# A change to a kernel

A Trainium2 kernel in raw Bass. Each change is traced through the code before it is run; then its result is given, and at the end why.

## The inputs

From the reference program:

~~~python
kernel_name = 'mk_decoder_preln_d2_seqx_r4_00a3cb'
~~~

The reference program's inputs, by name, type and shape:

~~~text
x: float32 [4, 512, 256]
ctx_1024: float32 [4, 1024, 256]
L0_attn_Wq: float32 [256, 256]
L0_attn_bq: float32 [256]
L0_attn_Wk: float32 [256, 256]
L0_attn_bk: float32 [256]
L0_attn_Wv: float32 [256, 256]
L0_attn_bv: float32 [256]
L0_xattn_gamma_media: float32 [256]
L0_xattn_beta_media: float32 [256]
L0_xattn_gamma_lat: float32 [256]
L0_xattn_beta_lat: float32 [256]
L0_xattn_Wq: float32 [256, 1024]
L0_xattn_bq: float32 [1024]
L0_xattn_Wkv: float32 [256, 2048]
L0_xattn_bkv: float32 [2048]
L0_xattn_Wo: float32 [1024, 256]
L0_xattn_bo: float32 [256]
L0_ffn_w1: float32 [1024, 256]
L0_ffn_conv_w: float32 [1024, 1, 3]
L0_ffn_conv_b: float32 [1024]
L0_ffn_w2: float32 [256, 1024]
L1_attn_Wq: float32 [256, 256]
L1_attn_bq: float32 [256]
L1_attn_Wk: float32 [256, 256]
L1_attn_bk: float32 [256]
L1_attn_Wv: float32 [256, 256]
L1_attn_bv: float32 [256]
L1_attn_Wo: float32 [256, 256]
L1_attn_bo: float32 [256]
L1_xattn_Wq: float32 [256, 256]
L1_xattn_bq: float32 [256]
L1_xattn_Wk: float32 [256, 256]
L1_xattn_bk: float32 [256]
L1_xattn_Wv: float32 [256, 256]
L1_xattn_bv: float32 [256]
L1_xattn_Wo: float32 [256, 256]
L1_xattn_bo: float32 [256]
L1_ffn_Wg: float32 [256, 8]
L1_ffn_bg: float32 [8]
L1_ffn_W1: float32 [8, 256, 256]
L1_ffn_b1: float32 [8, 256]
L1_ffn_W2: float32 [8, 256, 256]
L1_ffn_b2: float32 [8, 256]
~~~

## The kernel

This version passes the check below. Parts that the changes do not touch are left out, as marked.

~~~python
import concourse.bass as bass
import numpy as np
from concourse import mybir
from contextlib import ExitStack
F32 = mybir.dt.float32
F16 = mybir.dt.float16
BF16 = mybir.dt.bfloat16
ALU = mybir.AluOpType
ACT = mybir.ActivationFunctionType
AX = mybir.AxisListType
B, S, D = 4, 512, 256
NCTX = 1024
# ... lines 13 to 59 left out
        self.sem = ctx.enter_context(nc.semaphore(name))
        self.per_batch, self.credit = per_batch, credit
    def at(self, b, n):
        return b * self.per_batch + n + self.credit
class Order:
    def __init__(self, eng, sem):
        self.eng, self.sem, self.n = eng, sem, 0
# ... lines 67 to 69 left out
    def wait(self, lag=0):
# ... lines 71 to 74 left out
def decoder(nc, x_dram, ctx_dram, ctxT_dram, w_dram, moe_in, tern_in, col_in, row_in, b2_in, mask_in,
            rope_q_in, rope_k_in, ident_in, ident16_in, out):
    c_ = ExitStack()
    with c_:
        def sb(name, shape, dt=F32):
            return c_.enter_context(nc.sbuf_tensor(name, shape, dt))
        def sig(name, per_batch=0, credit=0):
            return Signal(nc, c_, name, per_batch, credit)
# ... lines 83 to 94 left out
        rope_q = sb("rope_q", [P, 2, S])
# ... lines 96 to 185 left out
        dq = lay.pair([DC, S])
# ... lines 187 to 191 left out
        rt = lay.take([2, 2, S])
# ... lines 193 to 215 left out
        ps = c_.enter_context(nc.psum_tensor("ps", [P, 8, 512], F32))
# ... lines 217 to 251 left out
        g_scale, g_scaled = sig("g_scale", NT), sig("g_scaled", NT)
        g_t, g_quant, gq_t, gq_done = sig("g_t", NT), sig("g_quant", NT), sig("gq_t", NT), sig("gq_done", NT)
        f_mm, f_added = sig("f_mm", NT), sig("f_added", NT)
        lq_mm, lq_hi, lq_lo = sig("lq_mm", 4), sig("lq_hi", 4), sig("lq_lo", 4)
        cr_hi, cr_lo = sig("cr_hi", DC), sig("cr_lo", DC)
        kp_mm, kp_table, kp_raw, kp_mul, kp_sum = (sig("kp_mm", 8), sig("kp_table", 4), sig("kp_raw", 4), sig("kp_mul", 4),
# ... lines 258 to 263 stand in the diff
        sh_in = sig("sh_in", 2 * GROUPS * 16)
        b_mm, b_exp, pv_mm = sig("b_mm", 192), sig("b_exp", 192), sig("pv_mm", 8 * 48)
        o_copied = sig("o_copied", 2 * GROUPS)
        lx_mm, lx_added = sig("lx_mm", 2 * NT), sig("lx_added", 2 * NT)
        r_logits, r_onehot, r_oT, r_mT, r_b2 = (sig("r_logits", 1), sig("r_onehot", 1), sig("r_oT", 1),
# ... lines 269 to 276 left out
        def C(name, i=0):
            return col[:, bass.ds(COL[name] + i, 1)]
# ... lines 279 to 302 left out
        class Mode:
# ... lines 304 to 328 left out
            def upto(self, t):
                return min(self.n_scores, self.per_group + LEAD + t)
            def part(self, a):
                g_, r = divmod(a, self.per_group)
                pp, r = divmod(r, NT * self.nch)
# ... lines 334 to 340 stand in the diff
        @block.sync
        def _(sp):
            def load_context(t):
                sp.dma_start(ctx_tok, ctx_dram[bass.ds(t, 1)].rearrange("b (i p) d -> p (b i) d", p=P)).then_inc(c_in.sem, 16)
            sp.sem_inc(x_out.sem, 1)
# ... lines 346 to 356 left out
            for dst, src in [(rope_q, rope_q_in), (rope_k, rope_k_in)]:
# ... lines 358 to 363 left out
            def transpose_hi(b, n, s_, later):
# ... lines 365 to 367 left out
                sp.dma_start_transpose(xpT[s_][0], xq[s_][0]).then_inc(th_in[s_].sem, 16)
            def transpose_lo(b, n, s_):
                sp.wait_ge(s_lo.sem, s_lo.at(b, n + 1))
                sp.dma_start_transpose(xpT[s_][1], xq[s_][1]).then_inc(tl_in[s_].sem, 16)
            for b in range(B):
# ... lines 373 to 377 left out
                for it in range(NTI // 2 - 1):
                    for s_ in range(2):
                        transpose_hi(b, 2 * it + 2 + s_, s_, True)
                        transpose_lo(b, 2 * it + 2 + s_, s_)
# ... lines 382 to 384 left out
                def stack_keys(m_, p_):
                    c, jj = divmod(p_, 4)
                    n = (S, NCTX)[m_]
                    for copy, part in enumerate((0, 0, 1)):
# ... lines 389 to 392 left out
                sp.wait_ge(lq_lo.sem, lq_lo.at(b, 1))
                for p_ in range(2, 4):
                    stack_keys(0, p_)
                sp.wait_ge(lq_lo.sem, lq_lo.at(b, 3))
# ... lines 397 to 426 left out
        def _(pool):
# ... lines 428 to 436 left out
            def key_sum(b, j):
                if j < 2:
                    pool.wait_ge(kp_table.sem, kp_table.at(b, 2 * j + 2))
                else:
                    pool.wait_ge(kp_mul.sem, kp_mul.at(b, 2 * j - 2))
                nc.gpsimd.tensor_tensor(kr[j][:, 0, :], kr[j][:, 0, :], kr[j][:, 1, :], ALU.add).then_inc(kp_sum.sem, 1)
            def key_lo(b, j):
                c, t0 = j // 2, 512 * (j % 2)
                nc.gpsimd.tensor_tensor(dk[1][:, c, t0:t0 + 512], kr[j][:, 0, :], dk[0][:, c, t0:t0 + 512], ALU.subtract)\
                  .then_inc(kp_lo.sem, 1)
            def later_keys(b, j):
                c, t0 = j // 2, 512 * (j % 2)
                for s_ in range(2):
                    pool.wait_ge(kp_raw.sem, kp_raw.at(b, 2 * (j - 2) + s_ + 1))
                    nc.gpsimd.tensor_tensor(kr[j][:, s_, :], kr[j][:, s_, :], rope_k[:, s_, t0:t0 + 512], ALU.mult).then_inc(kp_mul.sem, 1)
                key_sum(b, j)
                pool.wait_ge(kp_sum.sem, kp_sum.at(b, j + 1))
                nc.gpsimd.tensor_copy(dk[0][:, c, t0:t0 + 512], kr[j][:, 0, :]).then_inc(kp_later_hi.sem, 1)
# ... lines 455 to 462 stand in the diff
                pool.wait_ge(rp_hi.sem, rp_hi.at(b, 2))
                nc.gpsimd.tensor_tensor(dq[1][:, 1, :], r_[:, 0, :], dq[0][:, 1, :], ALU.subtract).then_inc(rp_lo.sem, 1)
            def split_context(b):
                pool.wait_ge(craw_in.sem, craw_in.at(b, 16))
                pool.wait_ge(sl_free.sem, sl_free.at(b, 1))
                for c in range(DC):
                    nc.gpsimd.tensor_copy(crT[0][:, c, :], craw[:, c, :]).then_inc(cr_hi.sem, 1)
                for c in range(DC):
                    pool.wait_ge(cr_hi.sem, cr_hi.at(b, c + 1))
                    nc.gpsimd.tensor_tensor(crT[1][:, c, :], craw[:, c, :], crT[0][:, c, :], ALU.subtract).then_inc(cr_lo.sem, 1)
            def split_experts(b):
                pool.wait_ge(raw_in.sem, raw_in.at(b, 32))
                for k in range(2 * NE):
# ... lines 476 to 479 left out
                    nc.gpsimd.tensor_tensor(ew[:, k, 1, :], raw[k], ew[:, k, 0, :], ALU.subtract).then_inc(ew_lo.sem, 1)
# ... lines 481 to 521 left out
        def _(pe):
            mm = nc.tensor.matmul
            def product(out_, pairs):
                last, n = None, len(pairs)
                for k, ((lh, ll), (rh, rl_)) in enumerate(pairs):
# ... lines 527 to 530 left out
            def first_product(b, k, out_, pairs, y_left, hi_=y_hi, lo_=y_lo):
                for c, ((lh, ll), (rh, rl_)) in enumerate(pairs):
# ... lines 533 to 535 left out
                for c, ((lh, ll), (rh, rl_)) in enumerate(pairs):
# ... lines 537 to 856 left out
            def self_value(b, i):
                if i == 0:
                    pe.wait_ge(lq_lo.sem, lq_lo.at(b, 2 * DC))
# ... lines 860 to 863 left out
            def cross_value(b, i):
                if i == 0:
                    pe.wait_ge(kp_raw.sem, kp_raw.at(b, 4))
                elif i % 2 == 0:
# ... lines 868 to 872 left out
            def key_product(b, j, parts=(0, 1)):
                m, t0 = j // 2, 512 * (j % 2)
                for s_ in parts:
                    if j >= 2 and j + s_ > 2:
                        pe.wait_ge(kp_raw.sem, kp_raw.at(b, 2 * (j - 2) + s_))
                    last = product(ps[:, KEY_BANK[j][s_], :], [(W(("ck", "cks")[s_], c, P * m, P),
                                                                both(crT, slice(None), c, slice(t0, t0 + 512))) for c in range(DC)])
                    last.then_inc(kp_mm.sem, 1)
# ... lines 881 to 885 left out
            def select_k(b, m_, p_):
                if p_ % 4 == 0:
                    split, n = ((lq_lo, 2 * (p_ // 4) + 1), (kp_lo, 1 + 2 * (p_ // 4)))[m_]
                    pe.wait_ge(split.sem, split.at(b, n))
                if p_:
                    pe.wait_ge(k_st.sem, k_st.at(b, 2 * m_ + p_))
# ... lines 892 to 898 stand in the diff
                last.then_inc(sel_mm.sem, 1)
            def select_q(b, m_, p_):
                if p_ % 4 == 0:
                    split, n = ((lq_lo, 2 * (p_ // 4) + 2), (rp_lo, 1 + p_ // 4))[m_]
                    pe.wait_ge(split.sem, split.at(b, n))
                if p_:
                    pe.wait_ge(q_st.sem, q_st.at(b, LH // 2 * m_ + p_))
                elif m_:
                    pe.wait_ge(kp_table.sem, kp_table.at(b, 4))
                select(ps[:, 5 + m_, :], dq, 2, p_, 0).then_inc(sel_mm.sem, 1)
            def between_self(b, a):
                if a == 1:
                    self_product(b, 3)
                elif a in SELF_SELECT:
                    if a == SELF_SELECT[0]:
                        select_k(b, 0, 1)
                    select_q(b, 0, SELF_SELECT.index(a) + 1)
                elif a in SELF_VALUE:
# ... lines 917 to 923 stand in the diff
                        select_k(b, 1, 1)
                    select_q(b, 1, CROSS_SELECT.index(a) + 1)
                elif a in CROSS_VALUE:
                    cross_value(b, CROSS_VALUE.index(a))
            def attend(b, m_):
# ... lines 929 to 950 left out
                if m_ == 0:
                    pe.wait_ge(cr_lo.sem, cr_lo.at(b, DC))
                    key_product(b, 0, (0,))
                pe.wait_ge(y_ready.sem, y_ready.at(b, Y_FIRST[3 + 2 * m_] + 1))
                transpose_chunk(1, 1)
                if m_ == 0:
                    key_product(b, 0, (1,))
# ... lines 958 to 972 left out
            def first_query(b):
                for s_, name in enumerate(("cq", "cqs")):
                    for c in range(DC):
                        pe.wait_ge(y_hi.sem, y_hi.at(b, 2 * 4 + c + 1))
                        for part in range(2):
                            mm(ps[:, 2 + s_, :], W(name, c, 0, P)[part], yT[0][:, c, :], start=(c + part == 0), stop=False)
                for s_, name in enumerate(("cq", "cqs")):
                    for c in range(DC):
                        pe.wait_ge(y_lo.sem, y_lo.at(b, 2 * 4 + c + 1))
                        last = mm(ps[:, 2 + s_, :], W(name, c, 0, P)[0], yT[1][:, c, :], start=False, stop=(c == DC - 1))
                last.then_inc(rp_mm.sem, 1)
            def second_query(b):
                pe.wait_ge(kp_table.sem, kp_table.at(b, 2))
                for s_, name in enumerate(("cq", "cqs")):
                    last = product(ps[:, 4 + s_, :], [(W(name, c, P, P), both(yT, slice(None), c)) for c in range(DC)])
                last.then_inc(rp_mm.sem, 1)
            def cross_attention(b):
                key_product(b, 1)
# ... lines 991 to 998 stand in the diff
            def expert_hidden(b, e, par):
                for m in range(DC):
                    last = product(ps[:, 2 * par + m, :],
                                   [(tuple(ewc[:, bass.ds(2 * e * EW + HE * part + D * c + P * m, P)] for part in range(2)),
                                     both(zT, slice(None), c)) for c in range(DC)])
# ... lines 1004 to 1070 left out
        def _(act):
            A = nc.scalar.activation
            for k in range(WCH):
                act.wait_ge(w_in[k].sem, 16)
                A(wh[:, WC * k:WC * k + WC], stage[:, k, :], ACT.Copy).then_inc(w_hi.sem, 1)
            act.wait_ge(const_in.sem, 16 * 5)
            A(b2h[:], b2[:], ACT.Copy).then_inc(b2_hi.sem, 1)
            def load_table(slot, func):
                A(warm[:, slot:slot + 1], col[:, 0:1], func)
            def context_affine(t):
                for n in range(4):
                    act.wait_ge(c_t.sem, c_t.at(t, n + 1))
                    A(caff[:, n, :], ps[:, 4 + n, :], ACT.Identity, bias=C("bm", n % 2), scale=C("gm", n % 2)).then_inc(c_aff.sem, 1)
            def context_hi(t):
                for n in range(4):
                    act.wait_ge(c_aff.sem, c_aff.at(t, n + 1))
                    A(CTX_DST[n // 2][0][:, n % 2, :], caff[:, n, :], ACT.Copy).then_inc(c_hi.sem, 1)
            def next_hi(t):
                for c in range(DC):
                    act.wait_ge(n_t.sem, n_t.at(t, c + 1))
                    A(yT[0][:, c, :], ps[:, 6 + c, :], ACT.Copy).then_inc(n_hi.sem, 1)
# ... lines 1092 to 1095 left out
            def split_hi(b, k, dst, bias=None, only=range(DC)):
                for c in only:
                    act.wait_ge(y_t.sem, y_t.at(b, 2 * k + c + 1))
                    if bias:
                        A(dst[0][:, c, :], ps[:, c, :], ACT.Identity, bias=C(bias, c)).then_inc(y_hi.sem, 1)
                    else:
                        A(dst[0][:, c, :], ps[:, c, :], ACT.Copy).then_inc(y_hi.sem, 1)
            def unit_hi(b, h, par, k, n, bank=7):
                act.wait_ge(u_mm.sem, u_mm.at(b, n + 1))
                if k < 3:
                    A(kT[par][0][:, 512 * k:512 * k + 512], ps[:, bank, :], ACT.Identity, bias=C("xbk", h)).then_inc(u_hi.sem, 1)
                elif k == 3:
                    A(qT[par][0], ps[:, bank, :], ACT.Identity, bias=C("xbq", h)).then_inc(u_hi.sem, 1)
                else:
                    A(v[par][0][:, 4 * (k - 4):4 * (k - 4) + 4, :].rearrange("p a n -> p (a n)"), ps[:, bank, :], ACT.Copy)\
                        .then_inc(u_hi.sem, 1)
            def window_hi(t):
                for j in range(2):
                    act.wait_ge(a_q.sem, a_q.at(t, j + 1))
                    A(aqT[0][:, j, :], aff[:, j, :], ACT.Copy).then_inc(a_hi.sem, 1)
                for j in range(2):
                    act.wait_ge(a_proj.sem, a_proj.at(t, j + 3))
                    A(akT[0][:, j, :], ps[:, K_BANK[j], :], ACT.Identity, bias=C("abk", j)).then_inc(a_hi.sem, 1)
            def window_value_hi(b, j):
                act.wait_ge(av_mm.sem, av_mm.at(b, j + 1))
                if j < 2:
                    A(av[0][:, 2 * j:2 * j + 2, :].rearrange("p a n -> p (a n)"), ps[:, 4 + j, :], ACT.Copy).then_inc(av_hi.sem, 1)
                else:
                    A(av[0][:, NT, :], ps[:, 1, 0:D], ACT.Copy).then_inc(av_hi.sem, 1)
# ... lines 1125 to 1141 left out
            def exps(b, n, i, reused=True):
# ... lines 1143 to 1145 left out
                A(xp[:, i % 2, :], banks(3 * (i % 2), 3), ACT.Exp, bias=nm[:, i:i + 1], scale=-1.0, accum_out=sums[:, i:i + 1]).then_inc(s_exp.sem, 1)
            def scaled_hi(b, n, i, turn=None):
# ... lines 1148 to 1150 left out
                A(xq[i % 2][0], xp[:, i % 2, :], ACT.Copy, scale=rs[:, i:i + 1]).then_inc(s_hi.sem, 1)
            def output_hi(b, h):
                act.wait_ge(o_q.sem, o_q.at(b, h + 1))
                A(oT[0][:, bass.ds(h, 1), :].rearrange("p a n -> p (a n)"), rt_o, ACT.Copy).then_inc(o_hi.sem, 1)
            def last_output_hi(b, k):
                act.wait_ge(o_q.sem, o_q.at(b, XH + k))
                at = slice(D * k, D * k + D)
                A(oT[0][:, XH - 1, at], rt_o[:, at], ACT.Copy).then_inc(o_hi.sem, 1)
# ... lines 1159 to 1175 left out
            def latent(b):
# ... lines 1177 to 1179 left out
                A(CTX_DST[2][0][:, 1, :], ps[:, LAT_AT[1], :], ACT.Identity, bias=C("bl", 1), scale=C("gl", 1)).then_inc(y_hi.sem, 1)
                act.wait_ge(aff_done.sem, aff_done.at(b, 1))
                A(CTX_DST[2][0][:, 0, :], aff[:, 0, :], ACT.Copy).then_inc(y_hi.sem, 1)
# ... lines 1183 to 1187 left out
                for hp_ in range(XH // 2 - 1):
                    for s_ in range(2):
                        head(b, 2 * hp_ + 1 + s_, 1 - s_)
# ... lines 1191 to 1193 left out
            def bitnet(b):
                load_table(1, ACT.Silu)
                split_hi(b, 1, yT)
                def silu(m):
                    act.wait_ge(h_conv.sem, h_conv.at(b, m + 1))
                    A(g[:, m, :], conv[:, m % HB, :], ACT.Silu).then_inc(h_silu.sem, 1)
                for m in range(NM):
                    act.wait_ge(h_mm.sem, h_mm.at(b, m + 1))
                    A(conv[:, m % HB, :], ps[:, H_BANK[m % HB], :], ACT.Identity, bias=C("cb", m), scale=taps[:, 3 * m + 1:3 * m + 2])\
# ... lines 1203 to 1207 left out
                def scaled(i):
                    act.wait_ge(g_scale.sem, g_scale.at(b, i + 1))
                    A(gt[:, i % 2, :], banks(G_BANK[i], 2), ACT.Identity, bias=C("round"),
# ... lines 1211 to 1213 left out
                for j in range(NT):
                    act.wait_ge(gq_t.sem, gq_t.at(b, j + 1))
                    A(gq[:, :, P * j:P * j + P], ps[:, GQ_BANK[j % 2], :].bitcast(F16).rearrange("p (m n) -> p m n", m=NM), ACT.Copy)\
# ... lines 1217 to 1219 left out
            def values_hi(b, n, t, bank):
                act.wait_ge(lv_mm.sem, lv_mm.at(b, n + 1))
                A(v17[:, 2 * t:2 * t + 2, :, 0:LD], ps[:, bank, :].rearrange("p (t h d) -> p t h d", t=2, d=LD), ACT.Copy)\
                    .then_inc(lv_hi.sem, 1)
            def attend(b, m_):
# ... lines 1225 to 1227 left out
                def copy_output(g_):
                    act.wait_ge(pv_mm.sem, pv_mm.at(b, 8 * (mode.step0 + (g_ + 1) * mode.nkt)))
                    A(o32[:, g_ % 2, :], ps[:, 7, :], ACT.Copy).then_inc(o_copied.sem, 1)
                for n in range(mode.tiles):
# ... lines 1232 to 1237 left out
                    A(pr_[:, n % RING, :], ps[:, 4 + n % 3, :], ACT.Exp).then_inc(b_exp.sem, 1)
                split_hi(b, 3 + 2 * m_, yT, bias=("sbv", "cbv")[m_], only=(0,))
                copy_output(GROUPS - 1)
                split_hi(b, 3 + 2 * m_, yT, bias=("sbv", "cbv")[m_], only=(1,))
            def key_hi(b, j):
                act.wait_ge(kp_sum.sem, kp_sum.at(b, j + 1))
                A(dk[0][:, 0, 512 * j:512 * j + 512], kr[j][:, 0, :], ACT.Copy).then_inc(kp_hi.sem, 1)
            def key_raw(b, j, s_):
                act.wait_ge(kp_mm.sem, kp_mm.at(b, 2 * j + s_ + 1))
                A(kr[j][:, s_, :], ps[:, KEY_BANK[j][s_], :], ACT.Identity, bias=C(("cbk", "cbks")[s_], 1)).then_inc(kp_raw.sem, 1)
            def first_query_hi(b):
                act.wait_ge(rp_sum.sem, rp_sum.at(b, 1))
                A(dq[0][:, 0, :], rt[:, 0, 0, :], ACT.Copy).then_inc(rp_hi.sem, 1)
            def self_hi(b, j):
                act.wait_ge(lq_mm.sem, lq_mm.at(b, j + 1))
                c = j // 2
                A((dk[0][:, c, 0:S], dq[0][:, c, :])[j % 2], ps[:, 4 + j, :], ACT.Identity, bias=C(("sbk", "sbq")[j % 2], c))\
                    .then_inc(lq_hi.sem, 1)
            def stacked_k(b, m_, p_):
                act.wait_ge(sel_mm.sem, sel_mm.at(b, 10 * m_ + 2 * p_ + 1))
                n = (S, NCTX)[m_]
                A(ks[:, p_, 0:n], banks(0 if m_ and p_ == 0 else 4, 1 + m_), ACT.Identity, bias=k_pad[:]).then_inc(k_st.sem, 1)
            def stacked_q(b, m_, p_):
                act.wait_ge(sel_mm.sem, sel_mm.at(b, 10 * m_ + (2 * p_ + 2 if p_ < 2 else p_ + 3)))
                A(qs[:, p_, :], ps[:, 5 + m_, :], ACT.Copy, scale=(LD ** -0.5, 1.0)[m_]).then_inc(q_st.sem, 1)
            def self_attention(b):
# ... lines 1264 to 1267 left out
                stacked_k(b, 0, 0)
# ... lines 1269 to 1271 left out
                for p_ in range(1, 8):
                    if p_ == 1:
                        stacked_k(b, 0, 1)
                    stacked_q(b, 0, p_)
                    if p_ == 2:
                        values_hi(b, 0, 0, 6)
                values_hi(b, 1, 1, 7)
                attend(b, 0)
            def cross_attention(b):
                key_hi(b, 0)
# ... lines 1282 to 1289 stand in the diff
                    if 2 <= p_ <= 4:
                        values_hi(b, p_, p_ - 2, 7)
                    if p_ == 1:
                        stacked_k(b, 1, 1)
                    stacked_q(b, 1, p_)
# ... lines 1295 to 1298 left out
            def routed(b):
# ... lines 1300 to 1305 left out
                for e in range(NE):
                    if e == 1:
                        act.wait_ge(r_oT.sem, r_oT.at(b, 1))
                        A(mT[0:NE, :], ps[0:NE, 5, :], ACT.Copy).then_inc(r_mT.sem, 1)
# ... lines 1310 to 1312 left out
                    for m in range(DC):
                        act.wait_ge(e_h.sem, e_h.at(b, 2 * e + m + 1))
                        A(hg[:, e % 2, m, :], ps[:, 2 * (e % 2) + m, :], ACT.Gelu, bias=C("b1", e * DC + m)).then_inc(e_gelu.sem, 1)
# ... lines 1316 to 1325 left out
        def _(dve):
            V = nc.vector
            own = Order(dve, dve_own.sem)
            TT, TS_, STT = V.tensor_tensor, V.tensor_scalar, V.scalar_tensor_tensor
            for signal in (u_lo, e_added, e_split):
                dve.sem_inc(signal.sem, 1)
            def weights_lo(k):
                dve.wait_ge(w_hi.sem, k + 1)
                at = slice(WC * k, WC * k + WC)
                TT(wl[:, at], stage[:, k, :], wh[:, at], ALU.subtract).then_inc(w_lo.sem, 1)
            def ternary(k):
                own.link(TS_(tstage[k], tstage[k], msc[:, k:k + 1], ROUND, ALU.mult, ALU.add))
                own.link(TS_(tstage[k], tstage[k], ROUND, -1.0, ALU.subtract, ALU.max))
                TS_(tern[:, k, :], tstage[k], 1.0, None, ALU.min).then_inc(t_done.sem, 1)
            dve.wait_ge(t_in.sem, 32)
            for k in range(2):
                V.tensor_reduce(wsum[:, k:k + 1], tstage[k], AX.X, ALU.add, apply_absolute_value=True).then_inc(t_sum.sem, 1)
            weights_lo(0)
            dve.wait_ge(t_all.sem, 1)
            own.link(TS_(mw[:], ps[:, 0, 0:2], 1.0 / (D * HID), 1e-5, ALU.mult, ALU.max))
# ... lines 1346 to 1353 left out
            def pair_moments(b, pair, twice=False):
# ... lines 1355 to 1359 left out
                if twice:
                    TS_(ve[:, at], mv[:, at, 1], 1.0 + 1e-5, 1e-10, ALU.mult, ALU.add).then_inc(var_ready.sem, 1)
                else:
                    TS_(ve[:, at], mv[:, at, 1], 1e-5, None, ALU.add).then_inc(var_ready.sem, 1)
            def normalise(b, k, src, dst):
                for i in range(NT):
                    if i % (NT // NORM_PARTS[k]) == 0:
                        dve.wait_ge(rstd_ready.sem, rstd_ready.at(b, NORM_AT[k] + i * NORM_PARTS[k] // NT + 1))
                    TS_(dst[:, i, :], src[:, i, :], mv[:, i, 0:1], rstd[:, i:i + 1], ALU.subtract, ALU.mult).then_inc(y_ready.sem, 1)
            def context_moments(t):
# ... lines 1370 to 1376 left out
                TS_(c_ve[:], c_mv[:, :, 1], 1e-5, None, ALU.add).then_inc(c_var.sem, 1)
            def context_rows(t):
                for i in range(2 * NT):
                    if i % NT == 0:
                        dve.wait_ge(c_rs.sem, c_rs.at(t, i // NT + 1))
                    TS_(ctx_tok[:, i, :], ctx_tok[:, i, :], c_mv[:, i, 0:1], c_rstd[:, i:i + 1], ALU.subtract, ALU.mult)\
                        .then_inc(c_ready.sem, 1)
            def context_lo(t, half):
                for n in range(2 * half, 2 * half + 2):
                    dve.wait_ge(c_hi.sem, c_hi.at(t, n + 1))
                    TT(CTX_DST[half][1][:, n % 2, :], caff[:, n, :], CTX_DST[half][0][:, n % 2, :], ALU.subtract).then_inc(c_lo.sem, 1)
# ... lines 1388 to 1391 left out
            def next_moments(t):
# ... lines 1393 to 1396 left out
                TS_(ve[:], mv[:, :, 1], 1e-5, None, ALU.add).then_inc(n_var.sem, 1)
            def next_rows(t):
                dve.wait_ge(n_rs.sem, n_rs.at(t, 1))
                for i in range(NT):
                    TS_(y[:, i, :], y[:, i, :], mv[:, i, 0:1], rstd[:, i:i + 1], ALU.subtract, ALU.mult).then_inc(n_ready.sem, 1)
            def next_lo(t):
                for c in range(DC):
                    dve.wait_ge(n_hi.sem, n_hi.at(t, c + 1))
                    TT(yT[1][:, c, :], ps[:, 6 + c, :], yT[0][:, c, :], ALU.subtract).then_inc(n_lo.sem, 1)
            def split_lo(b, k, dst, bias=None, only=range(DC)):
                for c in only:
                    dve.wait_ge(y_hi.sem, y_hi.at(b, 2 * k + c + 1))
                    if bias:
                        ins = STT(dst[1][:, c, :], ps[:, c, :], C(bias, c), dst[0][:, c, :], ALU.add, ALU.subtract)
                    else:
                        ins = TT(dst[1][:, c, :], ps[:, c, :], dst[0][:, c, :], ALU.subtract)
                    ins.then_inc(y_lo.sem, 1)
            def add_rows(bias):
                own.link(TT(x[:], x[:], rows4(R(bias)), ALU.add))
# ... lines 1416 to 1427 left out
            def window_lo(t):
                for j in range(2):
                    dve.wait_ge(a_proj.sem, a_proj.at(t, j + 1))
                    TS_(aff[:, j, :], ps[:, Q_BANK[j], :], C("abq", j), float(D) ** -0.5, ALU.add, ALU.mult).then_inc(a_q.sem, 1)
# ... lines 1432 to 1439 left out
            def window_value_lo(b, j):
                dve.wait_ge(av_hi.sem, av_hi.at(b, j + 1))
                if j < 2:
                    TT(av[1][:, 2 * j:2 * j + 2, :].rearrange("p a n -> p (a n)"), ps[:, 4 + j, :],
                       av[0][:, 2 * j:2 * j + 2, :].rearrange("p a n -> p (a n)"), ALU.subtract).then_inc(av_lo.sem, 1)
                else:
                    TT(av[1][:, NT, :], ps[:, 1, 0:D], av[0][:, NT, :], ALU.subtract).then_inc(av_lo.sem, 1)
            def windowed(b):
# ... lines 1448 to 1457 left out
                for half in range(2):
                    dve.wait_ge(a_pthi.sem, a_pthi.at(b, half + 1))
                    at = slice(4 * half, 4 * half + 4)
                    TT(a_pT[1][:, at, :].rearrange("p a n -> p (a n)"), ps[:, 2 + half, :],
                       a_pT[0][:, at, :].rearrange("p a n -> p (a n)"), ALU.subtract).then_inc(a_ptlo.sem, 1)
# ... lines 1463 to 1477 left out
            def maxes(b, n, i):
                dve.wait_ge(s_mm.sem, s_mm.at(b, n + 1))
                s_ = banks(3 * (i % 2), 3)
                TS_(s_, s_, -XS, None, ALU.mult, ALU.min, accum_out=nm[:, i:i + 1]).then_inc(s_max.sem, 1)
            def scale_of(b, n, i):
                dve.wait_ge(s_exp.sem, s_exp.at(b, n + 1))
                own.link(V.reciprocal(rs[:, i:i + 1], sums[:, i:i + 1]))
                TS_(rs[:, i:i + 1], rs[:, i:i + 1], PSC, None, ALU.mult).then_inc(s_rs.sem, 1)
            def scaled_lo(b, n, i, turn=None):
# ... lines 1487 to 1489 left out
                STT(xq[i % 2][1], xp[:, i % 2, :], rs[:, i:i + 1], xq[i % 2][0], ALU.mult, ALU.subtract).then_inc(s_lo.sem, 1)
            def output_full(b, h):
                dve.wait_ge(o_mm.sem, o_mm.at(b, NT * (h + 1)))
                TS_(rt_o, ps[:, 6, :], 1.0 / PSC, C("xbv", h), ALU.mult, ALU.add).then_inc(o_q.sem, 1)
            def output_lo(b, h):
                dve.wait_ge(o_hi.sem, o_hi.at(b, h + 1))
                TT(oT[1][:, bass.ds(h, 1), :].rearrange("p a n -> p (a n)"), rt_o,
                   oT[0][:, bass.ds(h, 1), :].rearrange("p a n -> p (a n)"), ALU.subtract).then_inc(o_lo.sem, 1)
            def last_output_full(b, k):
                dve.wait_ge(o_mm.sem, o_mm.at(b, NT * (XH - 1) + 2 * k + 2))
                at = slice(D * k, D * k + D)
                TS_(rt_o[:, at], ps[:, 2 if k else 6, at], 1.0 / PSC, C("xbv", XH - 1), ALU.mult, ALU.add).then_inc(o_q.sem, 1)
            def last_output_lo(b, k):
                dve.wait_ge(o_hi.sem, o_hi.at(b, XH + k))
                at = slice(D * k, D * k + D)
                TT(oT[1][:, XH - 1, at], rt_o[:, at], oT[0][:, XH - 1, at], ALU.subtract).then_inc(o_lo.sem, 1)
# ... lines 1506 to 1530 left out
            def latent(b):
# ... lines 1532 to 1535 left out
                TS_(aff[:, 0, :], ps[:, LAT_AT[0], :], C("gl", 0), C("bl", 0), ALU.mult, ALU.add).then_inc(aff_done.sem, 1)
# ... lines 1537 to 1539 left out
                for c in (1, 0):
                    TT(CTX_DST[2][1][:, c, :], aff[:, c, :], CTX_DST[2][0][:, c, :], ALU.subtract).then_inc(y_lo.sem, 1)
# ... lines 1542 to 1556 left out
                for k in range(2):
                    dve.wait_ge(xo_mm.sem, xo_mm.at(b, k + 1))
                    src = ps[:, 0:2, 0:D] if k else ps[:, 7, :].rearrange("p (a n) -> p a n", a=2)
                    TT(x[:, 2 * k:2 * k + 2, :], src, x[:, 2 * k:2 * k + 2, :], ALU.add).then_inc(xo_added.sem, 1)
                    centred(b, k)
            def centred(b, k):
# ... lines 1563 to 1570 left out
                TS_(ve[:, at], mv[:, at, 1], 1e-5, None, ALU.add).then_inc(var_ready.sem, 1)
                for i in range(2 * k, 2 * k + 2):
                    own.mark(TS_(y[:, i, :], x[:, i, :], mv[:, i, 0:1], None, ALU.subtract))
                own.wait()
                own.mark(V.tensor_reduce(quant[:, 0, 0, at], y[:, at, :], AX.X, ALU.max, apply_absolute_value=True))
            def scales(slots, src, scale_of_w=None, ready=None):
                am, ri, sc, iv = (slots[:, r] for r in range(4))
                own.link(V.tensor_reduce(am, src, AX.X, ALU.max, apply_absolute_value=True))
                own.link(TS_(ri, am, 1e-5, 1.0 / 127.0, ALU.max, ALU.mult))
# ... lines 1580 to 1586 left out
                own.mark(TS_(iv, ri, scale_of_w, None, ALU.mult))
                return iv
            def bitnet(b):
# ... lines 1590 to 1592 left out
                own.link(TT(am, am, rstd[:], ALU.mult))
                own.link(TS_(inv, am, 1e-5, 1.0 / 127.0, ALU.max, ALU.mult))
                own.link(V.reciprocal(sc, inv))
                own.link(TT(sc, sc, rstd[:], ALU.mult))
                for i in range(NT + 1):
                    if i < NT:
                        own.mark(TS_(y[:, i, :], y[:, i, :], sc[:, i:i + 1], ROUND, ALU.mult, ALU.add))
                    if i:
                        own.wait(1 if i < NT else 0)
                        TS_(y[:, i - 1, :], y[:, i - 1, :], ROUND, inv[:, i - 1:i], ALU.subtract, ALU.mult).then_inc(y_ready.sem, 1)
                split_lo(b, 1, yT)
                def before_tap(m):
                    dve.wait_ge(h_mid.sem, h_mid.at(b, m + 1))
                    dst = conv[:, m % HB, 1:S]
                    own.mark(STT(dst, ps[:, H_BANK[m % HB], 0:S - 1], taps[:, 3 * m:3 * m + 1], dst, ALU.mult, ALU.add))
                def after_tap(m):
                    dst = conv[:, m % HB, 0:S - 1]
                    STT(dst, ps[:, H_BANK[m % HB], 1:S], taps[:, 3 * m + 2:3 * m + 3], dst, ALU.mult, ALU.add).then_inc(h_conv.sem, 1)
# ... lines 1611 to 1619 left out
                def quantise(i):
# ... lines 1621 to 1624 left out
                    TS_(gi[:, q, :], gt[:, q, :], ROUND, None, ALU.subtract).then_inc(g_quant.sem, 1)
                def add_tile(j, iv):
                    dve.wait_ge(f_mm.sem, f_mm.at(b, j + 1))
                    own.wait()
                    STT(x[:, j, :], ps[:, F_BANK[j % 2], 0:D], iv, x[:, j, :], ALU.mult, ALU.add).then_inc(f_added.sem, 1)
# ... lines 1630 to 1648 left out
            def max_slot(b, mode, a):
# ... lines 1650 to 1654 left out
                if (a + 1) % mode.per_group == 0:
# ... lines 1656 to 1660 left out
                    else:
                        last = TS_(nm32[:, g_ % 2], by_ch[0], 1.0, None, ALU.mult)
                    last.then_inc(nm_done.sem, 1)
            def shift_split(b, mode, g_):
# ... lines 1665 to 1669 left out
                own.link(TS_(dst, src, 1.0 / 64.0, None, ALU.mult))
                STT(dst, src, sh_lo[0:32], dst, ALU.mult, ALU.subtract).then_inc(sl_free.sem, 1)
# ... lines 1672 to 1676 left out
            def outputs(b, mode, g_):
# ... lines 1678 to 1684 left out
                TT(y[:, :, d0:d0 + D // GROUPS].rearrange("p i (j d) -> p i j d", d=LD), o[:, :, :, 0:LD],
                   rl[:].unsqueeze(3).to_broadcast([P, NT, LH // GROUPS, LD]), ALU.mult)\
                    .then_inc((sl_free if g_ < GROUPS - 1 else y_ready).sem, 1)
            def key_table(b, j, s_):
                dve.wait_ge(kp_mm.sem, kp_mm.at(b, 2 * j + s_ + 1))
                STT(kr[j][:, s_, :], ps[:, KEY_BANK[j][s_], :], C(("cbk", "cbks")[s_], 0), rope_k[:, s_, 512 * j:512 * j + 512],
                    ALU.add, ALU.mult).then_inc(kp_table.sem, 1)
            def first_key_lo(b):
                dve.wait_ge(kp_hi.sem, kp_hi.at(b, 1))
                TT(dk[1][:, 0, 0:512], kr[0][:, 0, :], dk[0][:, 0, 0:512], ALU.subtract).then_inc(kp_first_lo.sem, 1)
            def rotate_query(b, m):
                dve.wait_ge(rp_mm.sem, rp_mm.at(b, m + 1))
                for s_, name in enumerate(("cbq", "cbqs")):
                    last = STT(rt[:, m, s_, :], ps[:, (2, 4)[m] + s_, :], C(name, m), rope_q[:, s_, :], ALU.add, ALU.mult)
                last.then_inc(rp_mul.sem, 1)
            def first_query_sum(b):
                r_ = rt[:, 0]
                dve.wait_ge(rp_mul.sem, rp_mul.at(b, 1))
                TT(r_[:, 0, :], r_[:, 0, :], r_[:, 1, :], ALU.add).then_inc(rp_sum.sem, 1)
            def first_query_lo(b):
                dve.wait_ge(rp_hi.sem, rp_hi.at(b, 1))
                TT(dq[1][:, 0, :], rt[:, 0, 0, :], dq[0][:, 0, :], ALU.subtract).then_inc(rp_lo.sem, 1)
            def attend(b, m_):
                mode = MODES[m_]
                for a in range(mode.upto(0)):
# ... lines 1710 to 1717 stand in the diff
                        shift_split(b, mode, GROUPS - 1)
                    if mode.output_after(2 * t) is not None:
                        outputs(b, mode, mode.output_after(2 * t))
                    slots(b, mode, mode.upto(2 * t + 1), mode.upto(2 * t + 2))
                    if 2 * t + 1 == mode.last_shift:
# ... lines 1723 to 1728 left out
                for c in range(DC):
                    split_lo(b, 3 + 2 * m_, yT, bias=("sbv", "cbv")[m_], only=(c,))
                    if m_ == 0:
                        key_table(b, 0, c)
                for i in range(NT + 1):
                    if i < NT:
                        dve.wait_ge(lx_mm.sem, lx_mm.at(b, NT * m_ + i + 1))
                        TT(x[:, i, :], ps[:, TILE_BANK[i], 0:D], x[:, i, :], ALU.add).then_inc(lx_added.sem, 1)
# ... lines 1737 to 1742 left out
            def self_lo(b, j):
                dve.wait_ge(lq_hi.sem, lq_hi.at(b, j + 1))
                c = j // 2
                hi, lo = (t[:, c, 0:S] for t in (dk, dq)[j % 2])
                STT(lo, ps[:, 4 + j, :], C(("sbk", "sbq")[j % 2], c), hi, ALU.add, ALU.subtract).then_inc(lq_lo.sem, 1)
            def first_q(b, m_):
                dve.wait_ge(sel_mm.sem, sel_mm.at(b, 10 * m_ + 2))
                TS_(qs[:, 0, :], ps[:, 5 + m_, :], (LD ** -0.5, 1.0)[m_], None, ALU.mult).then_inc(q_st.sem, 1)
# ... lines 1751 to 1757 left out
                attend(b, 0)
            def cross_attention(b):
                normalise(b, 3, x, y)
                first_key_lo(b)
                split_lo(b, 4, yT)
                for s_ in range(2):
                    key_table(b, 1, s_)
                rotate_query(b, 0)
                first_query_sum(b)
                first_query_lo(b)
                first_q(b, 1)
                attend(b, 1)
            def split_hidden(b, e, par):
                dve.wait_ge(e_gelu.sem, e_gelu.at(b, 2 * e + 2))
                own.link(V.tensor_copy(hgT[par][0], hg[:, par, :, :]))
                TT(hgT[par][1], hg[:, par, :, :], hgT[par][0], ALU.subtract).then_inc(e_split.sem, 1)
            def add_expert(b, e, par):
                dve.wait_ge(e_y.sem, e_y.at(b, e + 1))
                for i in range(NT):
                    last = STT(x[:, i, :], ps[:, OUT_BANK[e] + i // 2, D * (i % 2):D * (i % 2) + D],
                               lg[:, 4, i, bass.ds(e, 1)], x[:, i, :], ALU.mult, ALU.add)
                last.then_inc(e_added.sem, 1)
                dve.wait_ge(e_added.sem, e_added.at(b, e + 1))
            def routed(b):
# ... lines 1782 to 1784 left out
                own.link(TT(lg[:, 0], ps[:, 2, 0:NT * NE].rearrange("p (t e) -> p t e", t=NT), rows4(R("bg", NE)), ALU.add))
                own.link(V.tensor_reduce(lg[:, 1, :, 0], lg[:, 0], AX.X, ALU.max))
                own.link(TT(lg[:, 2], lg[:, 0], lg[:, 1, :, 0:1].to_broadcast([P, NT, NE]), ALU.is_ge))
                own.link(TT(lg[:, 3], lg[:, 2], rows4(R("order", NE)), ALU.mult))
# ... lines 1789 to 1792 left out
                for e in range(NE):
                    if e < NE - 1:
                        split_hidden(b, e + 1, (e + 1) % 2)
                    if e == 0:
                        dve.wait_ge(r_b2.sem, r_b2.at(b, 1))
                        own.link(TT(x[:], banks(6, 2).rearrange("p (a n) -> p a n", a=NT), x[:], ALU.add))
# ... lines 1799 to 1805 left out
                    elif e == 1:
                        next_moments(b + 1)
                    elif e == 2:
                        next_rows(b + 1)
                    elif e == 4:
                        next_lo(b + 1)
                    elif e in (3, 5):
# ... lines 1813 to 1822 left out
            for kind, r_ in ((0, 0), (0, 1), (1, 2), (2, 0), (2, 2), (3, 1)):
                dst = sel[:, kind].rearrange("p j (e d r) -> p j e d r", e=2, d=LD)[:, :, :, :, r_]
                TS_(dst, src, 1.0, None, ALU.mult).then_inc(sel_set.sem, 1)
            dve.wait_ge(const_in.sem, 16 * 5)
            own.mark(TS_(taps[:], col[:, COL["cw"]:COL["cw"] + 3 * NM], mw[:, 0:1], None, ALU.mult))
            pad = ident[:].rearrange("p (e h n) -> p h e n", e=2, h=2)
            own.mark(V.tensor_reduce(sh_lo[:], pad[:, 0, :, HC], AX.X, ALU.add))
            own.link(V.tensor_reduce(k_pad[:], pad[:, 1, :, HC], AX.X, ALU.add))
            own.link(TT(k_pad[:], k_pad[:], sh_lo[:], ALU.subtract))
            own.link(TS_(k_pad[:], k_pad[:], 64.0, None, ALU.mult))
            TS_(ks[:, 4, :], ks[:, 4, :], k_pad[:], None, ALU.mult).then_inc(pad_made.sem, 1)
            second = ident[:].rearrange("p (e n) -> p e n", n=16)[:, 0:2, 8:16]
            own.link(V.tensor_reduce(sh_lo[:], second, AX.XY, ALU.add))
            own.link(TS_(sh_lo[:], sh_lo[:], 1.0 / 64.0, None, ALU.mult))
            dve.wait_ge(b2_hi.sem, 1)
            TT(b2l[:], b2[:], b2h[:], ALU.subtract).then_inc(w_lo.sem, 1)
# ... lines 1839 to 1863 left out
    for p_ in range(4):
# ... lines 1865 to 1875 left out
def kernel(**inputs):
# ... lines 1877 to 1890 left out
    cbq, cbk = i["L1_xattn_bq"], i["L1_xattn_bk"]
# ... lines 1892 to 1914 left out
~~~

## The check

Each version is built for the chip and then run in the instruction-level simulator with its race detector on. The run must end, and the outputs must be finite and agree with the reference within bounds. A version can fail by a data race, a semaphore race, a deadlock, NaN or inf, wrong values, a read of memory that it has not written, or a refusal by the build. The simulator fills memory that was never written with NaN and refuses most reads of bytes that still belong to an earlier tile.

## Change 1, to the kernel above

~~~diff
--- before.py
+++ after.py
@@ -258,6 +258,7 @@
                                                    sig("kp_sum", 4))
         kp_hi, kp_first_lo, kp_later_hi, kp_lo = sig("kp_hi", 2), sig("kp_first_lo", 1), sig("kp_later_hi", 2), sig("kp_lo", 3)
         rp_mm, rp_mul, rp_sum, rp_hi, rp_lo = sig("rp_mm", 2), sig("rp_mul", 2), sig("rp_sum", 2), sig("rp_hi", 2), sig("rp_lo", 2)
+        rq_raw = sig("rq_raw", 2)
         lv_mm, lv_hi = sig("lv_mm", 6), sig("lv_hi", 6)
         ones_set = sig("ones_set", 1)
         sl_mm, sl_free, nm_done = sig("sl_mm", 2 * 112), sig("sl_free", 110), sig("nm_done", 2 * GROUPS)
@@ -334,7 +335,7 @@
                 i, ch = divmod(r, self.nch)
                 return g_, pp, i, ch
         SELF_SELECT, SELF_VALUE = (2, 4, 6, 7, 8, 9, 10), (3, 5, 11, 12)
-        CROSS_SELECT, CROSS_VALUE, CROSS_KEY = (3, 7, 11, 13, 14, 15, 16), (5, 6, 8, 9, 10, 12, 18, 19), (1, 2, 4)
+        CROSS_SELECT, CROSS_VALUE, CROSS_KEY = (3, 7, 11, 13, 14, 15, 16), (5, 6, 8, 9, 10, 12, 18, 19), (0, 1, 2, 4)
         MODES = [Mode(0, 1, 0, 0, 0), Mode(1, 2, 39, 40, 64)]
         assert [m.n_slots for m in MODES] == [39, 71]
         block = c_.enter_context(nc.Block())
@@ -455,8 +456,12 @@
                 pool.wait_ge(kp_later_hi.sem, kp_later_hi.at(b, j - 1))
                 key_lo(b, j)
             def finish_second_query(b):
+                r_ = rt[:, 1]
+                for s_ in range(2):
+                    pool.wait_ge(rq_raw.sem, rq_raw.at(b, s_ + 1))
+                    last = nc.gpsimd.tensor_tensor(r_[:, s_, :], r_[:, s_, :], rope_q[:, s_, :], ALU.mult)
+                last.then_inc(rp_mul.sem, 1)
                 pool.wait_ge(rp_mul.sem, rp_mul.at(b, 2))
-                r_ = rt[:, 1]
                 nc.gpsimd.tensor_tensor(r_[:, 0, :], r_[:, 0, :], r_[:, 1, :], ALU.add).then_inc(rp_sum.sem, 1)
                 pool.wait_ge(rp_sum.sem, rp_sum.at(b, 2))
                 nc.gpsimd.tensor_copy(dq[0][:, 1, :], r_[:, 0, :]).then_inc(rp_hi.sem, 1)
@@ -892,7 +897,7 @@
                 elif m_:
                     pe.wait_ge(kp_first_lo.sem, kp_first_lo.at(b, 1))
                 if m_ and p_ == 1:
-                    pe.wait_ge(rp_mul.sem, rp_mul.at(b, 2))
+                    pe.wait_ge(rq_raw.sem, rq_raw.at(b, 2))
                 bank = 0 if m_ and p_ == 0 else 4
                 for ch in range(1 + m_):
                     last = select(ps[:, bank + ch, :], dk, 0, p_, 512 * ch)
@@ -917,7 +922,7 @@
                     self_value(b, SELF_VALUE.index(a))
             def between_cross(b, a):
                 if a in CROSS_KEY:
-                    n = CROSS_KEY.index(a) + 1
+                    n = CROSS_KEY.index(a)
                     key_product(b, 2 + n // 2, (n % 2,))
                 elif a in CROSS_SELECT:
                     if a == CROSS_SELECT[0]:
@@ -991,8 +996,6 @@
                 transpose_y(b, 4)
                 first_query(b)
                 second_query(b)
-                pe.wait_ge(kp_table.sem, kp_table.at(b, 4))
-                key_product(b, 2, (0,))
                 select_k(b, 1, 0)
                 select_q(b, 1, 0)
                 attend(b, 1)
@@ -1282,8 +1285,11 @@
                 split_hi(b, 4, yT)
                 key_hi(b, 1)
                 first_query_hi(b)
+                act.wait_ge(rp_mm.sem, rp_mm.at(b, 2))
+                for s_, name in enumerate(("cbq", "cbqs")):
+                    A(rt[:, 1, s_, :], ps[:, 4 + s_, :], ACT.Identity, bias=C(name, 1)).then_inc(rq_raw.sem, 1)
+                stacked_k(b, 1, 0)
                 key_raw(b, 2, 0)
-                stacked_k(b, 1, 0)
                 key_raw(b, 2, 1)
                 key_raw(b, 3, 0)
                 for p_ in range(1, 8):
@@ -1710,8 +1716,6 @@
                     slots(b, mode, a, a + 1)
                     if m_ == 0 and a < 2:
                         self_lo(b, 2 + a)
-                    elif m_ == 1 and a == 0:
-                        rotate_query(b, 1)
                 for t in range(mode.steps):
                     slots(b, mode, mode.upto(2 * t), mode.upto(2 * t + 1))
                     if 2 * t == mode.last_shift:
~~~

### Trace

1. The diff, in order.
 - New `rq_raw = sig("rq_raw", 2)`.
 - `CROSS_KEY` becomes `(0, 1, 2, 4)`.
 - `finish_second_query` (Pool): waits for `rq_raw`, multiplies `rt[:, 1, s_]` by `rope_q`, increments `rp_mul` once.
 - PE `select_k` with m_=1, p_=1: its wait changes from `rp_mul` 2 to `rq_raw` 2 (banks 4, 5).
 - PE `between_cross`: `n` loses its `+ 1`.
 - PE `cross_attention`: the `kp_table` 4 wait and `key_product(b, 2, (0,))` leave.
 - ACT `cross_attention`: waits for `rp_mm` 2, writes banks 4 and 5 plus bias into `rt[:, 1]`, and runs `stacked_k(b, 1, 0)` before `key_raw(b, 2, 0)`.
 - DVE `attend`: `rotate_query(b, 1)` leaves.

2. Arithmetic of the second query. The old DVE form was (PSUM + C(name, 1)) * rope_q[:, s_]. The new one is ACT `Identity` with `bias=C(name, 1)`, scale 1, then a Pool multiply by the same `rope_q[:, s_, :]`. Names `cbq` and `cbqs` are the same columns that the DVE loop used, index m=1. The add and the multiply are unchanged in value up to rounding. ACT may read PSUM, and Pool sees only `rt` and `rope_q`, both SBUF, so the Trainium skill's rule on PSUM that GpSimd cannot touch it is kept.

3. Key indices. Trips: a=0 gives n=0, so j=2, part 0; a=1 gives n=1, j=2, part 1; a=2 gives n=2, j=3, part 0; a=4 gives n=3, j=3, part 1. Before, a=1, 2, 4 gave n=1, 2, 3. The four products keep their order, so `kp_mm` still reaches 5, 6, 7, 8 in turn. Value 0 is in neither `CROSS_SELECT` nor `CROSS_VALUE`. The PE `attend` loop that calls `between_cross` is left out; whether a=0 is passed to it cannot be read.

4. The removed `kp_table` 4 wait. Does part 0 of j=2 now overwrite a bank that DVE still reads? `key_product` itself waits only when `j + s_ > 2`, so 2 + 0 gets none. But `select_q(b, 1, 0)`, on the same PE before `attend`, takes `elif m_: pe.wait_ge(kp_table.sem, kp_table.at(b, 4))`. PE therefore has that wait behind it when a=0 arrives. The values of `KEY_BANK` are left out, yet the ordering against the table reads is at least what it was. `select_k(b, 1, 0)` now runs ahead of that wait by removal of the earlier copy: it writes banks 0 and 1. Could those be `KEY_BANK[1]`? The former code needed kp_table 4 both there and in `select_q`, whose bank is 6; the second copy would have been redundant then, so it does not settle the question. `select_k` does wait for `kp_lo` 1 and `kp_first_lo` 1.

5. Following that: Pool's `key_sum` for j=1 waits for `kp_table` 2*1+2 = 4, and ACT's `key_hi(b, 1)` waits for `kp_sum` 2. `kp_lo` counts three per batch while `kp_first_lo` carries j=0, so `kp_lo` 1 comes from `key_lo(b, 1)`, which subtracts from `kr[1][:, 0]` and so needs `key_sum(b, 1)` done. The caller is left out, but a correct j=1 low part must follow kp_table 4. So PE's wait on `kp_lo` 1 already stands after both table reads.

6. Banks 4 and 5. `second_query` writes them and increments `rp_mm` to 2 on its last matmul; PE completes matmuls in program order, so both banks are final when ACT's `rp_mm.at(b, 2)` passes. ACT raises `rq_raw` to 2b+1 and 2b+2. The next writer is `select_k(b, 1, 1)` at a=3, banks 4 and 5, behind `rq_raw.at(b, 2)` and `k_st.at(b, 3)`. Both ACT reads are then complete. No DVE reader of these two banks remains from the query.

7. `rp_mul` now has two incrementing engines. Could DVE's `rp_mul.at(b, 1)` be met by Pool's increment? DVE raises 1, waits for it, raises `rp_sum` 1; ACT's `first_query_hi` waits for `rp_sum` 1 ahead of its `rq_raw` increments; Pool multiplies only after `rq_raw`. So 1 is DVE's and 2 is Pool's. For batch b+1, DVE's increment must follow Pool's: Pool's wait for 2 leads to `rp_sum` 2, `rp_hi` 2, `rp_lo` 2, which PE takes in `select_q` at p_=4 (`1 + p_ // 4` = 2), and later PE output releases DVE. The order is fixed.

8. Pool's two multiplies share one increment. Does the wait for 2 cover s_=0? The Trainium skill's GPSIMD page says each core starts N+1 once its share of N is finished, and completion is true for all eight cores; hence the second multiply's completion implies the first on every core. The add reads the same partitions on the same cores. Its `rp_mul` wait covers both halves.

9. Pool's new operand `rope_q`: who orders the load before the read? DVE read `rope_q` in `rotate_query(b, 0)` before `rp_mul` 1, and the chain of step 7 carries that to Pool. DVE's own wait on the load is among hidden lines and unchanged.

10. `rt[:, 1]`, reused. ACT in batch b+1 overwrites it; the last readers are Pool's copy and subtract, ending in `rp_lo` 2. PE took `rp_lo` 2 in batch b before raising the next `rp_mm`, which ACT awaits. ACT writes earlier than DVE did, and `lay` may share bytes with other phases; ACT's write follows DVE's multiplies and add on `rt[:, 0]` of this same phase through `rp_sum`. Other tenants are hidden.

11. Deadlock. ACT order: `rp_sum` 1, `rp_mm` 2, `sel_mm` 11, then `kp_mm` 5, 6, 7. PE: `second_query`, `select_k` (sel_mm 11), `select_q` (12), score a=0, product (kp_mm 5), a=1 waits for `kp_raw` 1, a=2 for 2, a=3 for `k_st` 3 and `rq_raw` 2, a=4 for `kp_raw` 3. Had `key_raw(b, 2, 0)` stayed before `stacked_k`, a=0's scores would have waited on themselves; the diff swaps them, so k_st 3 precedes the kp_mm 5 wait. DVE `first_q` needs only sel_mm 12. Pool's `finish_second_query` needs `rq_raw`, available earlier than the old DVE increment. No cycle appears.

12. DVE's removal drops its wait for `rp_mm` 2. Later DVE `yT[1]` writes follow `y_hi`, itself after PE transposes issued behind `second_query`; nothing printed relied on the lost wait.

13. Weighing: no fault is found in the printed lines. The riskiest new access is Pool's in-place use of `rt[:, 1]`, closed by `pool.wait_ge(rq_raw.sem, rq_raw.at(b, s_ + 1))` and then `rp_mul.at(b, 2)`. The remaining doubt is the hidden call at a=0: if it were skipped, ACT and PE would hang. The forecast is a pass.

Verdict before the run: it passes the check (chance of passing: 84 in 100).

### Result

The version failed with a semaphore race.

~~~text
SemaphoreRace: Pool (I-1077) increments semaphore 224:rp_lo from 1 to 2 and is not ordered after PE (I-5094)'s wait for it >= 1, which can be met by DVE (I-26319) (incremented it to 1) and also by this update: on hardware the wait may pass after either.
~~~

## Trying a fix

PE's wait for `rp_lo` >= 1 is likely the one in `select_q(b, 1, 0)`, meant for DVE's increment in `first_query_lo`; Pool's increment to 2 ends `finish_second_query`. Before, Pool waited for `rotate_query(b, 1)`, which DVE ran after attention slot 0, hence after that PE wait. The removal of that call set the fault off: Pool now follows ACT's `rq_raw`, and ACT needs only `rp_sum` 1 and `rp_mm` 2. That orders Pool neither after PE's wait nor after DVE's first `rp_lo`. A repair can order it after either. Waiting for `rp_lo` 1 on Pool keeps the early multiply. Placed before the copy, it also puts Pool's `rp_hi` 2 behind DVE's wait for `rp_hi` 1. `rp_mul` and `rp_sum` are already ordered through `rp_sum` 1 and `rq_raw`.

~~~diff
--- before.py
+++ after.py
@@ -465,4 +465,5 @@
                 nc.gpsimd.tensor_tensor(r_[:, 0, :], r_[:, 0, :], r_[:, 1, :], ALU.add).then_inc(rp_sum.sem, 1)
                 pool.wait_ge(rp_sum.sem, rp_sum.at(b, 2))
+                pool.wait_ge(rp_lo.sem, rp_lo.at(b, 1))
                 nc.gpsimd.tensor_copy(dq[0][:, 1, :], r_[:, 0, :]).then_inc(rp_hi.sem, 1)
                 pool.wait_ge(rp_hi.sem, rp_hi.at(b, 2))
~~~

Pool's second `rp_lo` increment now follows DVE's first, which is the one PE's wait counts, so that wait cannot be met by Pool's increment alone. DVE's `first_query_lo` needs only ACT's `rp_hi` 1, which ACT raises before `rq_raw`; the new wait closes no cycle. No count changes. What remains is a fault that the race hid: another tenant of `rt[:, 1]`, the shared increment of the two multiplies, or the left-out call at a=0. Chance of passing: 77 in 100.

The patched version passed the check.

The run confirms that the wait cures the race; it was not run on a chip. It stands earlier than needed: by the printed lines just before the subtract would do (not run), since `rq_raw` already puts Pool's `rp_hi` 2 after ACT's `rp_hi` 1. As placed, Pool's copy also waits for `first_query_lo`. "ACT needs only `rp_sum` 1 and `rp_mm` 2" is too narrow: `key_hi(b, 1)`, earlier on ACT, waits for `kp_sum` 2. The slot 0 order rests on the left-out `slots`.

## Why change 1 failed

For a wait for at least a count, an increment that it did not count is safe when ordered after the wait, or after the increments that it counted. Printed lines show the old protection: `rotate_query(b, 1)` stood on DVE behind `first_query_lo` and behind `first_q(b, 1)`, whose wait for `sel_mm` 12 needs `select_q(b, 1, 0)` and so follows PE's wait for `rp_lo` 1. A chip can be harmed (not run): if Pool finishes first, PE may read `dq[1][:, 0, :]` before DVE has written it.

The trace in hindsight. Step 7 went wrong by stopping short. It asked "`rp_mul` now has two incrementing engines. Could DVE's `rp_mul.at(b, 1)` be met by Pool's increment?" and answered correctly for `rp_mul`, but never asked it of `rp_lo`, which step 7 itself names as a link. Writing out both chains, from ACT to DVE's `first_query_lo` and from ACT to Pool's subtract, would have shown that nothing printed joins them before PE's wait for 1.

Step 11 recorded that `rq_raw` is "available earlier than the old DVE increment" and used it only against deadlock. Step 12 listed just the `rp_mm` 2 wait for the removed call and concluded that "nothing printed relied on the lost wait". It missed the order given by the call's place on DVE, which had held Pool back.

Step 13's doubt about a=0 is not what the message reports, and the patched version passed with `CROSS_KEY` as change 1 left it.

To carry over. When a change alters what releases one producer of a shared counting semaphore, check for every downstream semaphore in that chain that its later increment is still ordered after the earlier producer's increment or after the waits for the lower count.
